# A change to a kernel

A Trainium2 kernel in raw Bass. Each change is traced through the code before it is run; then its result is given, and at the end why.

## The inputs

The reference program's inputs, by name, type and shape:

~~~text
L0_attn_x: float32 [32, 256, 128]
L0_attn_wq: float32 [128, 1024]
L0_attn_wk_down: float32 [128, 64]
L0_attn_wv_down: float32 [128, 64]
L0_attn_wk_up: float32 [32, 128]
L0_attn_wv_up: float32 [32, 128]
L0_attn_wo: float32 [1024, 128]
L0_ffn_switch_w: float32 [128, 8]
L0_ffn_switch_b: float32 [8]
L0_ffn_w1: float32 [8, 128, 512]
L0_ffn_b1: float32 [8, 512]
L0_ffn_w2: float32 [8, 512, 128]
L0_ffn_b2: float32 [8, 128]
L1_attn_w_qkv: float32 [384, 128]
L1_attn_w_out: float32 [128, 128]
L1_attn_b_out: float32 [128]
L1_ffn_w_gate: int32 [384, 128]
L1_ffn_w_up: int32 [384, 128]
L1_ffn_w_down: int32 [128, 384]
L2_attn_ln_gamma: float32 [128]
L2_attn_ln_beta: float32 [128]
L2_attn_W_in: float32 [128, 512]
L2_attn_b_in: float32 [512]
L2_attn_conv_w: float32 [256, 3]
L2_attn_conv_b: float32 [256]
L2_attn_W_delta: float32 [256, 256]
L2_attn_b_delta: float32 [256]
L2_attn_W_out: float32 [256, 128]
L2_attn_b_out: float32 [128]
L2_ffn_W1: float32 [8, 512, 128]
L2_ffn_b1: float32 [8, 512]
L2_ffn_W2: float32 [8, 128, 512]
L2_ffn_b2: float32 [8, 128]
L3_attn_w_in: float32 [256, 128]
L3_attn_b_in: float32 [256]
L3_attn_w_a: float32 [128, 1, 32]
L3_attn_b_a: float32 [128]
L3_attn_w_b: float32 [128, 1, 32]
L3_attn_b_b: float32 [128]
L3_attn_w_out: float32 [128, 256]
L3_attn_b_out: float32 [128]
L3_ffn_wqkv: float32 [2, 128, 1536]
L3_ffn_q_scale: float32 [2, 64]
L3_ffn_k_scale: float32 [2, 64]
L3_ffn_wo: float32 [2, 512, 128]
L3_ffn_ln_g: float32 [2, 128]
L3_ffn_ln_b: float32 [2, 128]
L3_ffn_w1: float32 [2, 128, 682]
L3_ffn_b1: float32 [2, 682]
L3_ffn_w2: float32 [2, 341, 128]
L3_ffn_b2: float32 [2, 128]
~~~

## The kernel

This version passes the check below. Parts that the changes do not touch are left out, as marked.

~~~python
from contextlib import ExitStack
import numpy as np
import concourse.bass as bass
from concourse import mybir
# ... lines 5 to 10 stand in the diff
P = 128
B, T = 32, 256
N = B * T
C = 512
ROUNDS = N // (2 * C)
PAIRS = B // 2
EPS = 1e-5
NEG = -3.0e38
PRIME = 64
HEADS, N_KV, LAT = 8, 2, 32
# ... lines 21 to 27 left out
QKV = 3 * HEADS * DH
BLK = 32
class Step:
    def __init__(self, sem, by):
        self.sem, self.by, self.base, self.per = sem, by, by * PRIME, 0
        self.inc = (sem, by)
    def at(self, i, n=0):
        first = self.base + (n + 1) * self.by
        return (self.sem, i * (self.per * self.by) + first)
class Stage:
    def __init__(self, rounds, early=(), **per):
        self.rounds, self.early, self.per = rounds, early, per
    def __enter__(self):
        for name, per in self.per.items():
            STEPS[name].per = per
            STEPS[name].base += (name in self.early) * per * STEPS[name].by
    def __exit__(self, *_):
        for name, per in self.per.items():
            STEPS[name].base += self.rounds * per * STEPS[name].by
            STEPS[name].per = 0
STEPS = {}
NUMBER = []
# ... lines 50 to 59 stand in the diff
def cols(i, u, width, parts=2):
    return bass.ds(i * (parts * width) + u * width, width)
def build(nc, a, out):
    ctx = ExitStack()
    with ctx:
        def keep(name, shape, dt=F32):
            return ctx.enter_context(nc.sbuf_tensor(name, shape, dt))
        STEPS.clear()
        NUMBER.clear()
        for n in COMPUTE:
            STEPS[n] = Step(ctx.enter_context(nc.semaphore(n)), 1)
        for n in MOVES:
            STEPS[n] = Step(ctx.enter_context(nc.semaphore(n)), 16)
        for n in POOL_MOVES:
            STEPS[n] = Step(ctx.enter_context(nc.semaphore(n)), 16)
            STEPS[n].base = 0
        m = {
            "x": keep("x_res", [P, N]),
            "xn": keep("xn", [P, N + T]),
            "s": keep("s_branch", [P, N]),
            "ident": keep("ident", [P, P]),
            "mean": keep("mean_matrix", [P, P]),
            "causal": keep("causal", [P, 2, T]),
            "band": keep("band", [P, 2, T]),
            "eps": keep("eps", [P, 1]),
            "half": keep("minus_half", [P, 16]),
        }
        ps = ctx.enter_context(nc.psum_tensor("banks", [P, 8, C], F32))
        start(nc, m, a)
        layer_norm(nc, ps, m, m["x"], m["xn"])
        latent_attention(nc, ps, m, a)
        experts(nc, ps, m, a)
        layer_norm(nc, ps, m, m["x"], m["xn"])
        linear_attention(nc, ps, m, a)
        integer_ffn(nc, ps, m, a)
        layer_norm(nc, ps, m, m["x"], m["xn"])
        layer_norm(nc, ps, m, m["xn"], m["s"], (a["L2_attn_ln_gamma"], a["L2_attn_ln_beta"]))
        scan_mixer(nc, ps, m, a)
        grouped_ffn(nc, ps, m, a)
        layer_norm(nc, ps, m, m["x"], m["xn"])
# ... lines 100 to 106 left out
def on_chip(nc, mem):
    NUMBER.append(len(NUMBER))
    return lambda name, *shape, dt=F32: mem.enter_context(nc.sbuf_tensor(f"{name}_{NUMBER[-1]}", list(shape), dt))
def bank(ps, n, *shape):
    size = int(np.prod(shape))
    v = ps[:, n, 0:size]
    if len(shape) == 1:
        return v
    names = "abc"[:len(shape)]
    return v.rearrange(f"p ({' '.join(names)}) -> p {' '.join(names)}", **dict(zip(names[1:], shape[1:])))
def start(nc, m, a):
    S = STEPS
    with nc.Block() as block:
        @block.sync
        def _(sp):
            for step in [step for step in S.values() if step.base]:
                sp.sem_inc(step.sem, step.base)
        @block.gpsimd
        def _(pool):
            pool.memset(m["ident"][:], 0.0).then_inc(S["g1"].sem, 1)
# ... lines 127 to 135 left out
            for qb in range(2):
                pool.affine_select(out=m["causal"][:, qb, :], in_=m["causal"][:, qb, :], compare_op=ALU.is_ge,
                                   fill=NEG, base=qb * P, pattern=[[-1, T]], channel_multiplier=1)
                last = pool.affine_select(out=m["band"][:, qb, :], in_=m["band"][:, qb, :], compare_op=ALU.is_ge,
# ... lines 140 to 148 left out
    S = STEPS
    with nc.Block() as block:
        @block.sync
        def _(sp):
            for dst, src in pairs:
                sp.dma_start(dst, src).then_inc(S["loaded"].sem, 16)
            sp.wait_ge(S["loaded"].sem, S["loaded"].base + 16 * len(pairs))
# ... lines 156 to 159 left out
    S = STEPS
# ... lines 161 to 163 left out
        with Stage(R, silu=2, weighed=2, added=2), nc.Block() as block:
            @block.scalar
            def _(act):
                act.preload_act_table_set("silu_and_others")
                with act.Fori(0, R) as i:
                    for u in range(2):
                        act.wait_ge(*S["added"].at(i, u - 2))
                        act.wait_ge(S["first"].sem, PRIME)
                        act.activation(gate[:, u], m["xn"][:, cols(i, u, C)], ACT.Silu).then_inc(*S["silu"].inc)
            @block.vector
            def _(dve):
                with dve.Fori(0, R) as i:
                    for u in range(2):
                        add_gated(dve, m, gate, i, u)
            @block.sync
            def _(sp):
                with sp.Fori(0, R) as i:
                    for u in range(2):
                        sp.wait_ge(*S["added"].at(i, u))
                        sp.wait_ge(S["first"].sem, PRIME)
                        sp.dma_start(out[:, cols(i, u, C)], m["x"][:, cols(i, u, C)]).then_inc(S["stored"].sem, 16)
                sp.wait_ge(S["stored"].sem, 16 * (PRIME + 2 * R))
def add_gated(dve, m, gate, i, u):
    S = STEPS
# ... lines 188 to 192 left out
def layer_norm(nc, ps, m, src, dst, affine=None, shifted=False):
    S, W = STEPS, 4
    R = N // (W * C)
    with ExitStack() as mem:
        buf = on_chip(nc, mem)
# ... lines 198 to 206 left out
        with Stage(R, mean=W, centered=W, squared=W, variance=W, logged=W, deviation=W, scaled=W, normed=W,
                   copied=W), nc.Block() as block:
            @block.gpsimd
            def _(pool):
                if shifted:
                    pool.memset(hs[:], 0.0).then_inc(S["first"].sem, 1)
                    pool.wait_ge(S["first"].sem, S["first"].base + 1)
                    with pool.Fori(0, R) as i:
                        for u in range(W):
                            shift_in(pool, hs[:, u], src, i, u, C, S["centered"].at(i, u - W), W)
# ... lines 217 to 272 left out
def shift_in(pool, dst, src, i, u, width, free, parts=2, first=None):
    S = STEPS
    seqs = width // T
    pool.wait_ge(*free)
    pool.wait_ge(S["first"].sem, PRIME)
    for b in range(seqs):
        at = (i * (parts * width) + u * width if first is None else first) + b * T
        pool.tensor_copy(dst[0:64, b, :], src[0:64, bass.ds(at, T)])
        last = pool.tensor_copy(dst[64:128, b, 1:T], src[64:128, bass.ds(at, T - 1)])
    last.then_inc(*S["copied"].inc)
UNITS = [(u, qb, par, pp) for u in range(2) for qb in range(2) for par in range(2) for pp in range(2)]
TURN, MIX = 2, 4
STEPS_T = MIX + 19
def heads_of(pp, par):
    return [(a, 2 * pp + a, 2 * (2 * pp + a) + par) for a in range(2)]
def pass_over(eng, name, n, count):
    if count:
        eng.wait_ge(*STEPS[name].at(-1, n - 1))
        eng.sem_inc(STEPS[name].sem, count)
def first_ones(eng, name, events, made, make, first=0):
    skipped = 0
    for n, x in enumerate(events):
        if made(x):
            pass_over(eng, name, first + n - skipped, skipped)
            skipped = 0
            make(x)
        else:
            skipped += 1
    pass_over(eng, name, first + len(events) - skipped, skipped)
class Core:
    def __init__(self, nc, ps, m, mem, mask, scale, dv, k_tile, v_at):
        buf = on_chip(nc, mem)
        self.ps, self.m, self.mask, self.scale, self.dv, self.k_tile, self.v_at = ps, m, mask, scale, dv, k_tile, v_at
        self.tiles = 4 if dv == DH else 2
        self.qt = buf("qt", P, 2, 4, T)
        self.kt = buf("kt", P, 2, self.tiles, T)
        self.v = buf("v_tok", P, 2, 2, HEADS * DH if dv == DH else N_KV * LAT)
        self.pr = buf("probs", P, 4, 2, T)
        self.nm = buf("minus_max", P, 4, 2)
        self.pt = buf("probs_t", P, 2, C)
        self.sums = buf("row_sums", P, 2, 2, HEADS)
        self.rs = buf("inv_sums", P, 2, 2, HEADS)
        self.o = buf("attended_tok", P, 2, HEADS * dv)
    def pe_step(self, pe, i, t, ready):
        S, ps = STEPS, self.ps
        if t < 16:
            u, qb, par, pp = UNITS[t]
            rows, nk = slice(64 * par, 64 * par + 64), P * (qb + 1)
# ... lines 321 to 329 left out
        if 0 <= n < 16:
            u, qb, par, pp = UNITS[n]
# ... lines 332 to 337 left out
            mm.then_inc(*S["turned"].inc)
        n = t - MIX
        if 0 <= n < 16:
            u, qb, par, pp = UNITS[n]
            pe.wait_ge(*S["turned_sb"].at(i, n))
            if n % 4 == 0:
                pe.wait_ge(*S["attended"].at(i, n // 4 - 2))
# ... lines 345 to 350 left out
            mm.then_inc(*S["mixed"].inc)
    def act_step(self, act, i, t):
        S, ps = STEPS, self.ps
        if t < 16:
            u, qb, par, pp = UNITS[t]
            nk = P * (qb + 1)
            act.wait_ge(*S["rowmax"].at(i, t))
            if t % 4 == 0:
                act.wait_ge(*S["attended"].at(i, t // 4 - 4))
            for a, tile, head in heads_of(pp, par):
                scores = self.pr[:, t % 4, a, 0:nk]
                last = act.activation(scores, scores, ACT.Exp, bias=self.nm[:, t % 4, a:a + 1],
                                      accum_out=self.sums[:, u, qb, head:head + 1])
            last.then_inc(*S["exps"].inc)
        n = t - TURN
        if 0 <= n < 16:
            qb = UNITS[n][1]
            act.wait_ge(*S["turned"].at(i, n))
            act.wait_ge(*S["mixed"].at(i, n - 2))
            nk = P * (qb + 1)
            act.activation(self.pt[:, n % 2].rearrange("p (a k) -> p a k", a=2)[:, :, 0:nk],
                           bank(ps, 2 + n % 2, 2, T)[:, :, 0:nk], ACT.Copy).then_inc(*S["turned_sb"].inc)
    def dve_step(self, dve, i, t):
        S, ps = STEPS, self.ps
        if t < 16:
            u, qb, par, pp = UNITS[t]
            nk = P * (qb + 1)
            dve.wait_ge(*S["scores"].at(i, t))
            dve.wait_ge(*S["turned"].at(i, t - 4))
            dve.scalar_tensor_tensor(self.pr[:, t % 4, :, 0:nk], bank(ps, t % 2, 2, T)[:, :, 0:nk], self.scale,
                                     self.mask[:, qb:qb + 1, 0:nk].to_broadcast([P, 2, nk]), ALU.mult, ALU.add)\
                .then_inc(*S["masked"].inc)
            dve.wait_ge(*S["masked"].at(i, t))
            dve.tensor_reduce(self.nm[:, t % 4, :], self.pr[:, t % 4, :, 0:nk], AX.X, ALU.max, negate=True)\
                .then_inc(*S["rowmax"].inc)
        n = t - MIX - 1
        if 0 <= n < 16 and n % 4 == 3:
            u, qb = UNITS[n][0:2]
            dve.wait_ge(*S["mixed"].at(i, n))
            dve.reciprocal(self.rs[:, u, qb], self.sums[:, u, qb]).then_inc(*S["rowsum"].inc)
            dve.wait_ge(*S["rowsum"].at(i, n // 4))
            dve.wait_ge(*S["projected"].at(*self.o_read(i, n // 4)))
            dve.tensor_tensor(self.o[:, qb].rearrange("p (h d) -> p h d", h=HEADS),
                              bank(ps, 4 + qb, HEADS, self.dv),
# ... lines 395 to 414 stand in the diff
                    pe.matmul(ps[:, 0, h * LAT:(h + 1) * LAT], wqt[:, h], wkut[:], start=True, stop=True)
                for h in range(HEADS):
                    mm = pe.matmul(ps[32 * (h % 4):32 * (h % 4) + 32, 1, (h // 4) * P:(h // 4 + 1) * P], wvut[:],
                                   wo[:, h], start=True, stop=True)
# ... lines 419 to 529 stand in the diff
        sorted_x = nc.dram_tensor("sorted_x", [(TILES + 8) * P, P], F32).ap()
        sorted_y = nc.dram_tensor("sorted_y", [TILES * P, P], F32).ap()
        up_w, down_w = buf("w1b1", P, EXPERTS, FF0 + FT0), buf("w2b2", P, EXPERTS, FF0 + P)
        sw, sb = buf("switch_w", P, EXPERTS), buf("switch_b", P, EXPERTS)
        r = {"lg": buf("logits", P, TOK, EXPERTS), "prob": buf("prob", P, TOK), "zeros": buf("zero_rows", P, 8, P),
             "pos": buf("row_of_token", P, TOK, dt=U32), "tile": buf("expert_of_tile", P, TILES + 8, dt=I32)}
        load(nc, [(up_w[:, e, 0:FF0], a["L0_ffn_w1"][e]) for e in range(EXPERTS)]
             + [(down_w[:, e, 0:FF0].rearrange("p (f d) -> p f d", d=P),
# ... lines 538 to 546 left out
def tile_rows(dram, first, count):
    return dram[:].rearrange("(t p) d -> p t d", p=P)[:, bass.ds(first, count), :]
def router_logits(nc, ps, m, r, sw, sb, sorted_x):
    S, R = STEPS, ROUNDS
    with ExitStack() as mem:
        xf = on_chip(nc, mem)("xf", P, 2, C)
        copied = ["copied", "normed"]
        with Stage(R, copied=1, normed=1, projected=2, v1=2), nc.Block() as block:
            @block.gpsimd
            def _(pool):
                pool.memset(r["zeros"][:], 0.0).then_inc(S["g5"].sem, 1)
                pool.wait_ge(S["g5"].sem, S["g5"].base + 1)
                for k in range(TILES // 8 + 1):
                    pool.dma_start(tile_rows(sorted_x, 8 * k, 8), r["zeros"][:]).then_inc(*S[f"moved{k % 2}"].inc)
                with pool.Fori(0, R) as i:
                    pool.wait_ge(*S["projected"].at(i, -2))
                    pool.wait_ge(S["first"].sem, PRIME)
                    pool.tensor_copy(xf[:, 0], m["xn"][:, cols(i, 0, C)]).then_inc(*S["copied"].inc)
            @block.scalar
            def _(act):
                with act.Fori(0, R) as i:
                    act.wait_ge(*S["projected"].at(i, -1))
                    act.wait_ge(S["first"].sem, PRIME)
                    act.activation(xf[:, 1], m["xn"][:, cols(i, 1, C)], ACT.Copy).then_inc(*S["normed"].inc)
            @block.tensor
            def _(pe):
                with pe.Fori(0, R) as i:
                    for u in range(2):
                        pe.wait_ge(*S[copied[u]].at(i, 0))
                        pe.wait_ge(*S["v1"].at(i, u - 2))
                        for k in range(4):
                            mm = pe.matmul(ps[:, u, 8 * k:8 * k + 8], xf[:, u, k * P:(k + 1) * P], sw[:],
                                           start=True, stop=True)
                        mm.then_inc(*S["projected"].inc)
            @block.vector
            def _(dve):
                with dve.Fori(0, R) as i:
                    for u in range(2):
                        dve.wait_ge(*S["projected"].at(i, u))
                        dve.tensor_tensor(r["lg"][:, bass.ds(i * 8 + 4 * u, 4), :], bank(ps, u, 4, EXPERTS),
                                          sb[:].unsqueeze(1).to_broadcast([P, 4, EXPERTS]), ALU.add)\
                            .then_inc(*S["v1"].inc)
# ... lines 589 to 591 left out
def route(nc, ps, r):
    S = STEPS
    E = EXPERTS
    with ExitStack() as mem:
        buf = on_chip(nc, mem)
# ... lines 597 to 599 left out
        before, ones = buf("before", P, P), buf("ones", P, E * TOK)
        mx, oh, ex, big = buf("top", P, TOK), buf("chosen", P, TOK, E), buf("ex", P, TOK, E), buf("first_top", P, TOK)
        cnt, cum, pos = buf("count", P, E, TOK), buf("cum_count", P, E, TOK), buf("pos", P, E, TOK)
        ends, tiles, rows, adj = buf("row_ends", P, E + 1), buf("tile_ends", P, E + 1), buf("rows", P, E), buf("adj", P, E)
# ... lines 604 to 607 left out
        with Stage(1, v1=25, a1=1, m1=1), nc.Block() as block:
# ... lines 609 to 622 left out
            def _(pe):
                pe.wait_ge(S["g5"].sem, S["g5"].base + 2)
                pe.wait_ge(*S["v1"].at(0, 4))
                flat = oh[:].rearrange("p k e -> p (k e)")
                pe.matmul(ps[:, 2, :], before[:], flat, start=True, stop=True)
                pe.matmul(ps[:, 3, :], ones[:, 0:P], flat, start=True, stop=True).then_inc(*S["m1"].inc)
            @block.scalar
            def _(act):
                act.wait_ge(*S["v1"].at(0, 1))
                act.activation(ex[:], lg[:], ACT.Exp).then_inc(*S["a1"].inc)
# ... lines 633 to 694 left out
def scatter_tokens(nc, ps, m, r, sorted_x):
    S, R = STEPS, ROUNDS
    with ExitStack() as mem:
        buf = on_chip(nc, mem)
        xf, rows, idx = buf("xf", P, 2, C), buf("token_rows", P, 2, C), buf("row_idx", P, 2, 4, dt=U32)
        with Stage(R, copied=2, turned=2, turned_sb=2, g1=2, g2=2, moved0=4, moved1=4), nc.Block() as block:
            @block.scalar
            def _(act):
                with act.Fori(0, R) as i:
                    for u in range(2):
                        act.wait_ge(*S["turned"].at(i, u - 2))
                        act.wait_ge(S["first"].sem, PRIME)
                        act.activation(xf[:, u], m["xn"][:, cols(i, u, C)], ACT.Copy).then_inc(*S["copied"].inc)
            @block.tensor
            def _(pe):
                with pe.Fori(0, R) as i:
                    for u in range(2):
                        pe.wait_ge(*S["copied"].at(i, u))
                        pe.wait_ge(*S["turned_sb"].at(i, u - 2))
                        for k in range(4):
                            mm = pe.transpose(ps[:, u, k * P:(k + 1) * P], xf[:, u, k * P:(k + 1) * P], m["ident"][:])
                        mm.then_inc(*S["turned"].inc)
            @block.vector
            def _(dve):
                with dve.Fori(0, R) as i:
                    for u in range(2):
                        dve.wait_ge(*S["turned"].at(i, u))
                        dve.wait_ge(*S[f"moved{u}"].at(i, -1))
                        dve.tensor_copy(rows[:, u], ps[:, u]).then_inc(*S["turned_sb"].inc)
# ... lines 724 to 730 left out
                        pool.wait_ge(S["first"].sem, PRIME)
# ... lines 732 to 734 left out
                        pool.sem_inc(S["g2"].sem, 1)
# ... lines 736 to 742 left out
    S = STEPS
    R, LAG = TILES // 8, 2
    with ExitStack() as mem:
        buf = on_chip(nc, mem)
# ... lines 747 to 749 left out
        with Stage(R, made, turned=2, copied=2, up=8, gated=8, act_a=8, down=8, added=8, g1=8, g2=8, fetched0=1,
                   fetched1=1, stored0=1, stored1=1), nc.Block() as block:
# ... lines 752 to 758 left out
                        sp.wait_ge(S["first"].sem, PRIME)
                        sp.dma_start(tile_rows(sorted_y, i * 8 + 4 * u, 4), ys[:, u]).then_inc(*S[f"stored{u}"].inc)
                        sp.wait_ge(*S["turned"].at(i, u - 1))
                        sp.wait_ge(S["first"].sem, PRIME)
# ... lines 763 to 801 left out
            def _(pool):
                with pool.Fori(0, R) as i:
                    for n in range(8):
                        e = pool.value_load(r["tile"][0:1, bass.ds(i * 8 + n, 1)], min_val=0, max_val=EXPERTS - 1)
                        pool.wait_ge(*S["added"].at(i, n - 4))
                        pool.wait_ge(S["first"].sem, PRIME)
                        pool.tensor_copy(w2[:, n % 4], down_w[:, bass.ds(e, 1), :].rearrange("p a b -> p (a b)"))\
                            .then_inc(*S["g2"].inc)
# ... lines 810 to 813 left out
                act.wait_ge(S["first"].sem, PRIME)
# ... lines 815 to 829 left out
                dve.tensor_copy(xt[:, 1 - event], ps[:, 0]).then_inc(*S["copied"].inc)
# ... lines 831 to 834 left out
                dve.tensor_copy(xt[:, 0], ps[:, 0]).then_inc(*S["copied"].inc)
# ... lines 836 to 855 left out
    S, R = STEPS, ROUNDS
    with ExitStack() as mem:
        buf = on_chip(nc, mem)
        yg, idx, gate = buf("rows_got", P, 2, 4, P), buf("row_idx", P, 2, 4, dt=U32), buf("gate", P, 2, C)
        with Stage(R, g1=2, g2=2, moved0=4, moved1=4, v1=2, silu=2, turned=2, weighed=2, added=2), \
# ... lines 861 to 866 left out
                        pool.wait_ge(S["first"].sem, PRIME)
# ... lines 868 to 870 left out
                        pool.sem_inc(S["g2"].sem, 1)
# ... lines 872 to 876 left out
            def _(act):
                act.preload_act_table_set("silu_and_others")
                with act.Fori(0, R) as i:
                    for u in range(2):
                        act.wait_ge(*S["v1"].at(i, u))
                        act.activation(yg[:, u], yg[:, u], ACT.Silu).then_inc(*S["silu"].inc)
            @block.tensor
            def _(pe):
                with pe.Fori(0, R) as i:
                    for u in range(2):
                        pe.wait_ge(*S["silu"].at(i, u))
                        pe.wait_ge(*S["weighed"].at(i, u - 2))
                        for k in range(4):
                            mm = pe.transpose(ps[:, u, k * P:(k + 1) * P], yg[:, u, k], m["ident"][:])
                        mm.then_inc(*S["turned"].inc)
# ... lines 892 to 906 left out
def linear_attention(nc, ps, m, a):
    S = STEPS
    with ExitStack() as mem:
        buf = on_chip(nc, mem)
        wq, wout, bout, blocks = buf("wqkv1", P, 3 * P), buf("wout1", P, P), buf("bout1", P, 1), buf("blocks", P, P)
        xf, ks, kx, kp = buf("xf", P, 2, T), buf("k_min", P, 2, 2, P), buf("k_exp", P, 2, 2, P), buf("k_phi", P, 2, 2, P)
        va = buf("v_one", P, 2, 2, P + 1)
        qs, qx, qp = buf("q_min", P, 2, T), buf("q_exp", P, 2, T), buf("q_phi", P, 2, T)
        kv, kd = buf("kv_heads", P, 2, P), buf("k_heads", P, 2, P)
        z, y = buf("z_inv", P, 2, T), buf("y1", P, 2, T)
        load(nc, [(wq[:], a["L1_attn_w_qkv"]), (wout[:], a["L1_attn_w_out"]), (bout[:], column(a["L1_attn_b_out"]))])
        with Stage(PAIRS, copied=2, projected=2, m1=2, m2=2, m3=2, m4=2, v1=2, v2=2, v3=2, v4=2, v5=2, v6=2, v7=2,
# ... lines 919 to 935 left out
                        pool.wait_ge(S["first"].sem, PRIME)
                        pool.tensor_copy(xf[:, u], m["xn"][:, cols(i, u, T)]).then_inc(*S["copied"].inc)
# ... lines 938 to 985 left out
                        act.wait_ge(S["first"].sem, PRIME)
# ... lines 987 to 989 left out
            def _(dve):
                dve.wait_ge(S["g5"].sem, S["g5"].base + 3)
                with dve.Fori(0, PAIRS) as i:
                    for u in range(2):
                        k_ps = bank(ps, u, 2, 2, P)[:, :, 0]
# ... lines 995 to 1000 left out
                    for u in range(2):
                        k_ps = bank(ps, u, 2, 2, P)[:, :, 0]
# ... lines 1003 to 1024 left out
def integer_ffn(nc, ps, m, a):
    S, R = STEPS, ROUNDS
    FT = HID1 // P
    with ExitStack() as mem:
        buf = on_chip(nc, mem)
# ... lines 1030 to 1035 left out
        with Stage(R, up=2 * FT, act_a=2 * FT, gated=2 * FT, m1=2 * FT, silu=2, weighed=2, added=2), nc.Block() as block:
# ... lines 1037 to 1083 left out
def scan_mixer(nc, ps, m, a):
    S, R = STEPS, ROUNDS
    IT = INNER // P
    with ExitStack() as mem:
        buf = on_chip(nc, mem)
# ... lines 1089 to 1107 left out
        def rounds(eng, mine, front, turn):
# ... lines 1109 to 1119 left out
        with Stage(R, FRONT, m4=2, v7=4, v8=4, v9=4, added=2, **{n: 4 for n in FRONT}), nc.Block() as block:
# ... lines 1121 to 1154 left out
            def _(act):
                act.preload_act_table_set("sigmoid_and_others")
                act.wait_ge(S["g5"].sem, S["g5"].base + 1)
                def front(i, k):
                    for q in range(IT):
# ... lines 1160 to 1162 left out
                        act.activation(vp[:, slot(k, q), :, TAPS2 - 1:], bank(ps, q, 2, T), ACT.Identity,
                                       bias=bin_[:, q:q + 1]).then_inc(*S["a1"].inc)
# ... lines 1165 to 1191 left out
                        pool.tensor_tensor(bb[:, h], val[:, h], bb[:, h], ALU.subtract).then_inc(*S["g2"].inc)
# ... lines 1193 to 1253 left out
def grouped_ffn(nc, ps, m, a):
    S = STEPS
    R = GROUPS // 2
    IT = INTER // P
    with ExitStack() as mem:
        buf = on_chip(nc, mem)
# ... lines 1260 to 1263 left out
        with Stage(R, fetched0=4, fetched1=4, m1=2, v1=2, m2=4, silu=4, weighed=4, added=4), nc.Block() as block:
# ... lines 1265 to 1276 left out
                            sp.wait_ge(S["first"].sem, PRIME)
# ... lines 1278 to 1298 left out
            def _(act):
                act.preload_act_table_set("silu_and_others")
                with act.Fori(0, R) as i:
                    for k in range(4):
                        act.wait_ge(*S["m2"].at(i, k))
                        act.wait_ge(*S["added"].at(i, k - 2))
                        act.activation(gate[:, k % 2], ps[:, 2 + k % 2, :], ACT.Silu, bias=bc[:, k // 2:k // 2 + 1])\
                            .then_inc(*S["silu"].inc)
# ... lines 1307 to 1322 left out
    S = STEPS
# ... lines 1324 to 1327 left out
        buf = on_chip(nc, mem)
# ... lines 1329 to 1335 left out
            def _(dve):
                dve.memset(toep[:, 0], 0.0)
                dve.memset(zt[:], 0.0).then_inc(S["g5"].sem, 1)
            @block.gpsimd
            def _(pool):
                pool.memset(toep[:, 1], 0.0).then_inc(S["g5"].sem, 1)
# ... lines 1342 to 1345 left out
        W = 3 * BLK
# ... lines 1347 to 1355 left out
        with Stage(R, m1=8, a1=8, v1=8, m2=8, v2=8, a2=4, v3=4, v4=8, m3=4, a3=4), nc.Block() as block:
# ... lines 1357 to 1394 left out
                        act.wait_ge(S["first"].sem, PRIME)
# ... lines 1396 to 1430 left out
    S = STEPS
    QW = HEADS * DH
    with ExitStack() as mem:
        buf = on_chip(nc, mem)
# ... lines 1435 to 1437 left out
        st, tw, ot = buf("qk_rot", P, 2, 2 * QW), buf("qk_cross", P, 2, 2 * QW), buf("ot", P, 4, T)
        ss, rn = buf("sumsq", P, 2, 16), buf("rnorm", P, 2, 16)
        core = Core(nc, ps, m, mem, m["band"], 8.0, DH, lambda tile: tile, lambda head: head * DH)
# ... lines 1441 to 1443 left out
        when = {t: [] for t in range(STEPS_T)}
        for first, r in ((0, 2), (10, 0)):
# ... lines 1446 to 1458 left out
        order = [x for t in range(STEPS_T) for x in when[t]]
        early = lambda x: x[0] in ("q", "k", "v", "qt", "kt") and x[1] < 2
        at = {x: n for n, x in enumerate(order)}
# ... lines 1462 to 1467 left out
        core.o_read = lambda i, w: (i, at["ot", w - 2] if w >= 2 else at["ot", w + 2] - len(order))
# ... lines 1469 to 1513 left out
        with Stage(PAIRS, made, copied=2, projected=len(order), freed_act=len(by_act), freed_dve=len(by_dve), squared=4,
                   sumsq=4, rnorm=4, v1=4, straight=4, crossed=4, rotated=4, unit=4, **CORE), nc.Block() as block:
# ... lines 1516 to 1545 left out
                    pool.tensor_tensor(rn[:, r % 2], rn[:, r % 2], m["half"][:], ALU.pow).then_inc(*S["rnorm"].inc)
# ... lines 1547 to 1565 left out
            def _(pe):
                first_ones(pe, "projected", order, early, lambda x: pe_event(pe, -1, x))
                with pe.Fori(0, PAIRS) as i:
                    for t in range(STEPS_T):
                        core.pe_step(pe, i, t, lambda i, u: [freed(i, at[x, 2 * u + 1] - (0 if u else len(order)))
                                                             for x in ("kt", "v")])
                        for x in when[t]:
                            pe_event(pe, i, x)
# ... lines 1574 to 1620 left out
                dve.tensor_tensor(st[:, r % 2], st[:, r % 2], tw[:, r % 2], ALU.add).then_inc(*S["rotated"].inc)
# ... lines 1622 to 1646 left out
    S, R = STEPS, ROUNDS
    FT = 3
    with ExitStack() as mem:
        buf = on_chip(nc, mem)
# ... lines 1651 to 1654 left out
        with Stage(R, up=2 * FT, act_a=2 * FT, gated=2 * FT, m1=2 * FT, added=2), nc.Block() as block:
# ... lines 1656 to 1675 left out
            def _(act):
                act.preload_act_table_set("gelu_and_others")
                with act.Fori(0, R) as i:
                    for h in range(2 * FT):
                        act.wait_ge(*S["up"].at(i, h))
                        act.wait_ge(*S["gated"].at(i, h - 2))
                        act.activation(gg[:, h % 2], ps[:, 2 * (h % 2) + 1, :], ACT.Gelu,
                                       bias=b1[:, 1, h % FT:h % FT + 1]).then_inc(*S["act_a"].inc)
# ... lines 1684 to 1697 left out
    half = np.arange(0, DH, 2, dtype=np.float32)
# ... lines 1699 to 1741 left out
~~~

## The check

Each version is built for the chip and then run in the instruction-level simulator with its race detector on. The run must end, and the outputs must be finite and agree with the reference within bounds. A version can fail by a data race, a semaphore race, a deadlock, NaN or inf, wrong values, a read of memory that it has not written, or a refusal by the build. The simulator fills memory that was never written with NaN and refuses most reads of bytes that still belong to an earlier tile.

## Change 1, to the kernel above

~~~diff
--- before.py
+++ after.py
@@ -5,6 +5,7 @@
 F32 = mybir.dt.float32
 I32 = mybir.dt.int32
 U32 = mybir.dt.uint32
+BF16 = mybir.dt.bfloat16
 ALU = mybir.AluOpType
 ACT = mybir.ActivationFunctionType
 AX = mybir.AxisListType
@@ -50,10 +51,11 @@
 COMPUTE = [
     "mean", "centered", "squared", "variance", "deviation", "logged", "scaled", "normed", "copied",
     "projected", "freed_act", "freed_dve", "scores", "masked", "rowmax", "exps", "turned", "turned_sb",
-    "mixed", "rowsum", "attended", "table", "sumsq", "rnorm", "straight", "crossed", "rotated", "unit",
+    "mixed", "rowsum", "widened", "attended", "table", "sumsq", "rnorm", "straight", "crossed", "rotated", "unit",
     "up", "act_a", "act_b", "gated", "down", "silu", "weighed", "added", "prep", "prep_sb",
     "m1", "m2", "m3", "m4", "v1", "v2", "v3", "v4", "v5", "v6", "v7", "v8", "v9", "a1", "a2", "a3",
     "a4", "g1", "g2", "g3", "g4", "g5", "t_add", "first",
+    "spread", "spread_sb", "q_ps", "q_sb", "k_ps", "k_sb", "v_ps", "v_sb", "o_ps", "o_sb",
 ]
 MOVES = ["loaded", "stored", "fetched0", "fetched1", "stored0", "stored1"]
 POOL_MOVES = ["moved0", "moved1"]
@@ -395,20 +397,34 @@
                               self.rs[:, u, qb].unsqueeze(2).to_broadcast([P, HEADS, self.dv]), ALU.mult)\
                 .then_inc(*S["attended"].inc)
 CORE = dict(scores=16, masked=16, rowmax=16, exps=16, turned=16, turned_sb=16, mixed=16, rowsum=4, attended=4)
+def rounds_of(eng, rounds, lead, tail, body):
+    for i in range(-lead, 1):
+        body(i)
+    with eng.Fori(1, rounds - 1) as i:
+        body(i)
+    for i in range(rounds - 1, rounds + tail):
+        body(i)
+def there(i, n, per, rounds):
+    return not isinstance(i, int) or 0 <= i * per + n < rounds * per
 def latent_attention(nc, ps, m, a):
     S = STEPS
+    W = 3 * P
     with ExitStack() as mem:
         buf = on_chip(nc, mem)
         wqt, wkut, wvut, wo = buf("wqt", P, HEADS, P), buf("wkut", P, LAT), buf("wvut", P, LAT), buf("wo0", P, HEADS, P)
         wkd, wvd = buf("wkd", P, N_KV * LAT), buf("wvd", P, N_KV * LAT)
-        wq, wk, wv = buf("wq_lat", P, HEADS, 64), buf("wk_lat", P, N_KV, 2, 64), buf("wo_lat", P, 2, P)
-        xf, ot = buf("xf", P, 2, T), buf("ot", P, 2, 2, T)
-        core = Core(nc, ps, m, mem, m["causal"], float(P) ** -0.5, LAT, lambda tile: tile // 2,
-                    lambda head: head // 4 * LAT)
+        wq, wk, wv = buf("wq_lat", P, 2, P), buf("wk_lat", P, 2, 4, LAT), buf("wo_lat", P, 2, P)
+        xf = buf("xf", P, 2, T)
+        qt, kt, v = buf("qt", P, 2, 2, T), buf("kt", P, 2, 2, T), buf("v_tok", P, 2, 2, N_KV * LAT)
+        pr, nm, pt = buf("probs", P, 2, 2, W), buf("minus_max", P, 2, 2, 2), buf("probs_t", P, 4, 2, W)
+        sums, rs = buf("row_sums", P, 2, 2, HEADS), buf("inv_sums", P, 2, HEADS)
+        wide = buf("inv_wide", P, 2, HEADS * LAT)
+        rt, ot = buf("inv_spread", P, 2 * T), buf("ot", P, 2, T)
+        hide, one = buf("hide", P, 3, P, dt=BF16), buf("ident_bf", P, P, dt=BF16)
         load(nc, [(wqt[:], a["L0_attn_wq"]), (wkut[:], a["L0_attn_wk_up"]), (wvut[:], a["L0_attn_wv_up"]),
                   (wo[:], a["L0_attn_wo"].rearrange("(h d) o -> d h o", d=P)),
                   (wkd[:], a["L0_attn_wk_down"]), (wvd[:], a["L0_attn_wv_down"])])
-        with Stage(1, prep=1, prep_sb=2), nc.Block() as block:
+        with Stage(1, prep=1, prep_sb=1), nc.Block() as block:
             @block.tensor
             def _(pe):
                 for h in range(HEADS):
@@ -419,111 +435,197 @@
                 mm.then_inc(*S["prep"].inc)
             @block.vector
             def _(dve):
-                dve.memset(wq[:], 0.0)
-                dve.memset(wk[:], 0.0).then_inc(*S["prep_sb"].inc)
-                dve.wait_ge(*S["prep_sb"].at(0, 0))
+                for qb in range(2):
+                    dve.tensor_copy(hide[:, qb:1 + 2 * qb], m["causal"][:, qb, 0:(qb + 1) * P].rearrange("p (k t) -> p k t", t=P))
+                dve.tensor_copy(one[:], m["ident"][:])
+                for c in range(2):
+                    dve.tensor_copy(wk[:, c], wkd[:, c * LAT:(c + 1) * LAT].unsqueeze(1).to_broadcast([P, 4, LAT]))
                 dve.wait_ge(*S["prep"].at(0, 0))
-                dve.tensor_copy(wq[:, :, 0:LAT], bank(ps, 0, HEADS, LAT))
-                dve.tensor_copy(wv[:], bank(ps, 1, 2, P))
-                for half in range(2):
-                    last = dve.tensor_copy(wk[:, :, half, 0:LAT], wkd[:].rearrange("p (k l) -> p k l", k=N_KV))
-                last.then_inc(*S["prep_sb"].inc)
-        when = {t: [] for t in range(STEPS_T)}
-        for k in range(4):
-            when[2 + k].append((1, k))
-            when[10 + k].append((0, k))
-        for u in range(2):
-            when[8 * u + 12].append((u, 4))
-            when[8 * u + MIX + 10].append((u, 5))
-        order = [x for t in range(STEPS_T) for x in when[t]]
-        at = {x: n for n, x in enumerate(order)}
-        PER = len(order)
-        core.o_read = lambda i, w: (i, at[0, 4] if w >= 2 else at[1, 4] - PER)
-        early = lambda x: x[0] == 0 and x[1] < 4
-        def pe_part(pe, i, x):
-            u, k = x
-            e = at[x]
-            o = ps[:, 6 + e % 2]
-            pe.wait_ge(*S["freed_dve"].at(i, e - 2))
-            if k < 2:
-                if k == 0:
-                    pe.wait_ge(*S["copied"].at(i, 1 - u))
-                for tile in range(2):
-                    mm = pe.matmul(o[:, tile * T:(tile + 1) * T],
-                                   wq[:, 2 * (2 * k + tile):2 * (2 * k + tile) + 2].rearrange("p h l -> p (h l)"),
-                                   xf[:, u], start=True, stop=True)
-            elif k == 2:
-                for kv in range(N_KV):
-                    mm = pe.matmul(o[:, kv * T:(kv + 1) * T], wk[:, kv].rearrange("p h l -> p (h l)"),
-                                   xf[:, u], start=True, stop=True)
-            elif k == 3:
-                for tb in range(2):
-                    mm = pe.matmul(o[:, tb * 64:(tb + 1) * 64], xf[:, u, tb * P:(tb + 1) * P], wvd[:],
-                                   start=True, stop=True)
-            elif k == 4:
-                pe.wait_ge(*S["attended"].at(i, 2 * u + 1))
-                for c in range(2):
-                    for qb in range(2):
-                        mm = pe.transpose(o[:, (2 * c + qb) * P:(2 * c + qb + 1) * P],
-                                          core.o[:, qb, c * P:(c + 1) * P], m["ident"][:])
-            else:
-                pe.wait_ge(*S["freed_dve"].at(i, at[u, 4]))
-                for c in range(2):
-                    mm = pe.matmul(o[:, 0:T], wv[:, c], ot[:, u, c], start=(c == 0), stop=(c == 1))
-            mm.then_inc(*S["projected"].inc)
-        def dve_part(dve, i, x):
-            u, k = x
-            dve.wait_ge(*S["projected"].at(i, at[x]))
-            if k == 0:
-                dve.wait_ge(*S["scores"].at(i, -1 if u else 7))
-            if k == 3:
-                dve.wait_ge(*S["mixed"].at(i, -1 if u else 7))
-            src = ps[:, 6 + at[x] % 2]
-            if k < 2:
-                last = dve.tensor_copy(core.qt[:, u, 2 * k:2 * k + 2].rearrange("p a t -> p (a t)"), src)
-            elif k == 2:
-                last = dve.tensor_copy(core.kt[:, u].rearrange("p a t -> p (a t)"), src)
-            elif k == 3:
-                last = dve.tensor_copy(core.v[:, u].rearrange("p a t -> p (a t)"), src[:, 0:P])
-            elif k == 4:
-                last = dve.tensor_copy(ot[:, u].rearrange("p a t -> p (a t)"), src)
-            else:
-                last = dve.tensor_copy(m["s"][:, cols(i, u, T)], src[:, 0:T])
-            last.then_inc(*S["freed_dve"].inc)
-        with Stage(PAIRS, ["copied", "projected", "freed_dve"], copied=2, projected=PER, freed_dve=PER, **CORE), \
-                nc.Block() as block:
+                dve.tensor_scalar(wq[:].rearrange("p c l -> p (c l)"), ps[:, 0, 0:2 * P], float(P) ** -0.5, None,
+                                  ALU.mult)
+                dve.tensor_copy(wv[:], bank(ps, 1, 2, P)).then_inc(*S["prep_sb"].inc)
+        def here(i, n, per):
+            return there(i, n, per, PAIRS)
+        def pe_scores(pe, i, j):
+            u, c, s = j % 8 // 4, j % 4 // 2, j % 2
+            pe.wait_ge(*S["exps"].at(i, j - 2))
+            if j % 4 == 0:
+                pe.wait_ge(*S["k_sb"].at(i, j // 4))
+                pe.wait_ge(*S["q_sb"].at(i, j // 4))
+            b0 = 2 * s
+            for e in range(2):
+                pe.matmul(ps[:, b0 + e, 0:W], one[:], hide[:].rearrange("p k t -> p (k t)"), start=True, stop=False)
+            for e in range(2):
+                rows = slice(32 * (2 * s + e), 32 * (2 * s + e) + 32)
+                pe.matmul(ps[:, b0 + e, P:W], qt[rows, u, c, P:T], kt[rows, u, c, :], start=False, stop=False)
+            for e in range(2):
+                rows = slice(32 * (2 * s + e), 32 * (2 * s + e) + 32)
+                mm = pe.matmul(ps[:, b0 + e, 0:P], qt[rows, u, c, 0:P], kt[rows, u, c, 0:P], start=False, stop=True)
+            mm.then_inc(*S["scores"].inc)
+        def pe_turn(pe, i, j):
+            pe.wait_ge(*S["exps"].at(i, j))
+            pe.wait_ge(*S["turned_sb"].at(i, j - 1))
+            for e in range(2):
+                for k in range(3):
+                    mm = pe.transpose(ps[:, 4 + e, k * P:(k + 1) * P], pr[:, j % 2, e, k * P:(k + 1) * P], m["ident"][:])
+            mm.then_inc(*S["turned"].inc)
+        def pe_mix(pe, i, g):
+            u, c = g % 4 // 2, g % 2
+            pe.wait_ge(*S["turned_sb"].at(i, 2 * g + 1))
+            pe.wait_ge(*S["v_sb"].at(i, g // 2))
+            if c == 0:
+                pe.wait_ge(*S["attended"].at(i, g // 2 - 1))
+            for kb in range(2):
+                for r in range(4):
+                    mm = pe.matmul(ps[32 * r:32 * r + 32, 6, c * T + kb * P:(c + 1) * T], v[:, u, kb, c * LAT:(c + 1) * LAT],
+                                   pt[:, (2 * g + r // 2) % 4, r % 2, kb * T:T + kb * P], start=(kb == 0), stop=(kb == 1))
+            mm.then_inc(*S["mixed"].inc)
+        def pe_spread(pe, i, n):
+            pe.wait_ge(*S["widened"].at(i, n))
+            if here(i, n + 2, 2):
+                pe.wait_ge(*S["k_sb"].at(i, n + 2))
+            for c in range(2):
+                for qb in range(2):
+                    mm = pe.transpose(ps[:, 7, (2 * c + qb) * P:(2 * c + qb + 1) * P],
+                                      wide[:, qb, c * P:(c + 1) * P], m["ident"][:])
+            mm.then_inc(*S["spread"].inc)
+        def pe_project(pe, i, n, w, name):
+            for c in range(2):
+                mm = pe.matmul(ps[:, 7, c * T:(c + 1) * T], w(c), xf[:, n % 2], start=True, stop=True)
+            mm.then_inc(*S[name].inc)
+        def pe_out(pe, i, n):
+            pe.wait_ge(*S["attended"].at(i, n))
+            for c in range(2):
+                mm = pe.matmul(ps[:, 7, 0:T], wv[:, c], ot[:, c], start=(c == 0), stop=(c == 1))
+            mm.then_inc(*S["o_ps"].inc)
+        def pe_v(pe, i, n):
+            for tb in range(2):
+                mm = pe.matmul(ps[:, 7, T + tb * 64:T + (tb + 1) * 64], xf[:, n % 2, tb * P:(tb + 1) * P], wvd[:],
+                               start=True, stop=True)
+            mm.then_inc(*S["v_ps"].inc)
+        names = dict(copied=2, scores=8, rowmax=8, exps=8, turned=8, turned_sb=8, mixed=4, rowsum=2, widened=2, g2=2, spread=2,
+                     spread_sb=2, attended=2, q_ps=2, q_sb=2, k_ps=2, k_sb=2, v_ps=2, v_sb=2, o_ps=2, o_sb=2)
+        with Stage(PAIRS, **names), nc.Block() as block:
+            @block.tensor
+            def _(pe):
+                def body(i):
+                    for t in range(8):
+                        u, at = t // 4, t % 4
+                        if here(i, t + 1, 8):
+                            pe_scores(pe, i, t + 1)
+                        if here(i, t - 1, 8):
+                            pe_turn(pe, i, t - 1)
+                        if t % 2 and here(i, (t - 3) // 2, 4):
+                            pe_mix(pe, i, (t - 3) // 2)
+                        if at == 0 and here(i, u - 1, 2):
+                            pe_spread(pe, i, u - 1)
+                        if at == 1 and here(i, u + 1, 2):
+                            pe.wait_ge(*S["k_sb"].at(i, u + 1))
+                            pe.wait_ge(*S["spread_sb"].at(i, u - 1))
+                            pe_project(pe, i, u + 1, lambda c: wq[:, c], "q_ps")
+                        if at == 2:
+                            pe.wait_ge(*S["q_sb"].at(i, u + 1 if here(i, u + 1, 2) else u))
+                            if here(i, u - 1, 2):
+                                pe_out(pe, i, u - 1)
+                            if here(i, u + 1, 2):
+                                pe_v(pe, i, u + 1)
+                        if at == 3 and here(i, u + 2, 2):
+                            pe.wait_ge(*S["o_sb"].at(i, u - 1))
+                            pe.wait_ge(*S["v_sb"].at(i, u + 1))
+                            pe.wait_ge(*S["copied"].at(i, u + 2))
+                            pe_project(pe, i, u + 2, lambda c: wk[:, c].rearrange("p r l -> p (r l)"), "k_ps")
+                rounds_of(pe, PAIRS, 1, 1, body)
             @block.gpsimd
             def _(pool):
-                pass_over(pool, "copied", 0, 1)
-                pool.tensor_copy(xf[:, 0], m["xn"][:, 0:T]).then_inc(*S["copied"].inc)
-                with pool.Fori(0, PAIRS) as i:
-                    for u in (1, 0):
-                        pool.wait_ge(*S["projected"].at(i, at[u, 3] - PER))
-                        pool.wait_ge(S["first"].sem, PRIME)
-                        at_u = bass.ds(i * (2 * T) + (T if u else 2 * T), T)
-                        pool.tensor_copy(xf[:, u], m["xn"][:, at_u]).then_inc(*S["copied"].inc)
-            @block.tensor
-            def _(pe):
-                first_ones(pe, "projected", order, early, lambda x: pe_part(pe, -1, x))
-                with pe.Fori(0, PAIRS) as i:
-                    for t in range(STEPS_T):
-                        core.pe_step(pe, i, t, lambda i, u: [S["freed_dve"].at(i, at[u, 3] - (0 if u else PER))])
-                        for x in when[t]:
-                            pe_part(pe, i, x)
+                def body(i):
+                    for u in range(2):
+                        if here(i, u - 1, 2):
+                            pool.wait_ge(*S["rowsum"].at(i, u - 1))
+                            pool.wait_ge(*S["spread"].at(i, u - 2))
+                            pool.sem_inc(S["g2"].sem, 1)
+                            pool.tensor_copy(wide[:].rearrange("p q (h l) -> p (q h) l", l=LAT),
+                                             rs[:].rearrange("p q h -> p (q h)").unsqueeze(2)
+                                             .to_broadcast([P, 2 * HEADS, LAT])).then_inc(*S["widened"].inc)
+                        if here(i, u + 2, 2):
+                            pool.wait_ge(*S["v_ps"].at(i, u))
+                            pool.wait_ge(S["first"].sem, PRIME)
+                            pool.tensor_copy(xf[:, u], m["xn"][:, bass.ds((i * 2 + u + 2) * T, T)]).then_inc(*S["copied"].inc)
+                rounds_of(pool, PAIRS, 1, 1, body)
             @block.scalar
             def _(act):
                 act.preload_act_table_set("exp_and_others")
-                with act.Fori(0, PAIRS) as i:
-                    for t in range(STEPS_T):
-                        core.act_step(act, i, t)
+                def exps(i, j):
+                    u, c, s = j % 8 // 4, j % 4 // 2, j % 2
+                    act.wait_ge(*S["rowmax"].at(i, j))
+                    act.wait_ge(*S["turned"].at(i, j - 2))
+                    if j % 4 == 0:
+                        act.wait_ge(*S["rowsum"].at(i, j // 4 - 2))
+                    for e in range(2):
+                        head = 4 * c + 2 * s + e
+                        for qb in range(2):
+                            span = slice(qb * P, P + qb * T)
+                            last = act.activation(pr[:, j % 2, e, span], ps[:, 2 * s + e, span], ACT.Exp,
+                                                  bias=nm[:, s, qb, e:e + 1], accum_out=sums[:, u, qb, head:head + 1])
+                    last.then_inc(*S["exps"].inc)
+                def body(i):
+                    for t in range(8):
+                        u, at = t // 4, t % 4
+                        if here(i, t, 8):
+                            exps(i, t)
+                        if at == 0 and here(i, u - 1, 2):
+                            act.wait_ge(*S["spread"].at(i, u - 1))
+                            act.wait_ge(*S["attended"].at(i, u - 2))
+                            act.activation(rt[:], ps[:, 7], ACT.Copy).then_inc(*S["spread_sb"].inc)
+                        if at == 1 and here(i, u + 1, 2):
+                            act.wait_ge(*S["q_ps"].at(i, u + 1))
+                            act.wait_ge(*S["scores"].at(i, 4 * u - 1))
+                            act.activation(qt[:, 1 - u], bank(ps, 7, 2, T), ACT.Copy).then_inc(*S["q_sb"].inc)
+                        if at == 2:
+                            if here(i, u - 1, 2):
+                                act.wait_ge(*S["o_ps"].at(i, u - 1))
+                            if here(i, u + 1, 2):
+                                act.wait_ge(*S["v_ps"].at(i, u + 1))
+                                act.wait_ge(*S["mixed"].at(i, 2 * u - 1))
+                                act.activation(v[:, 1 - u], ps[:, 7, T:T + P].rearrange("p (t l) -> p t l", t=2),
+                                               ACT.Copy).then_inc(*S["v_sb"].inc)
+                            if here(i, u - 1, 2):
+                                act.wait_ge(S["first"].sem, PRIME)
+                                act.activation(m["s"][:, bass.ds((i * 2 + u - 1) * T, T)], ps[:, 7, 0:T], ACT.Copy)\
+                                    .then_inc(*S["o_sb"].inc)
+                rounds_of(act, PAIRS, 1, 1, body)
             @block.vector
             def _(dve):
-                first_ones(dve, "freed_dve", order, early, lambda x: dve_part(dve, -1, x))
-                with dve.Fori(0, PAIRS) as i:
-                    for t in range(STEPS_T):
-                        core.dve_step(dve, i, t)
-                        for x in when[t]:
-                            dve_part(dve, i, x)
+                def rowmax(i, j):
+                    s = j % 2
+                    dve.wait_ge(*S["scores"].at(i, j))
+                    dve.wait_ge(*S["exps"].at(i, j - 2))
+                    dve.tensor_reduce(nm[:, s, 0], ps[:, 2 * s:2 * s + 2, 0:P], AX.X, ALU.max, negate=True)
+                    dve.tensor_reduce(nm[:, s, 1], ps[:, 2 * s:2 * s + 2, P:W], AX.X, ALU.max, negate=True)\
+                        .then_inc(*S["rowmax"].inc)
+                def body(i):
+                    for t in range(8):
+                        u, at = t // 4, t % 4
+                        if at == 0 and here(i, u - 1, 2):
+                            dve.wait_ge(*S["exps"].at(i, t - 1))
+                            dve.wait_ge(*S["widened"].at(i, u - 2))
+                            dve.reciprocal(rs[:], sums[:, 1 - u]).then_inc(*S["rowsum"].inc)
+                        if at == 2 and here(i, u - 1, 2):
+                            dve.wait_ge(*S["mixed"].at(i, 2 * u - 1))
+                            dve.wait_ge(*S["spread_sb"].at(i, u - 1))
+                            dve.wait_ge(*S["o_ps"].at(i, u - 2))
+                            dve.tensor_tensor(ot[:], bank(ps, 6, 2, T), rt[:].rearrange("p (c t) -> p c t", c=2), ALU.mult)\
+                                .then_inc(*S["attended"].inc)
+                        if here(i, t + 1, 8):
+                            rowmax(i, t + 1)
+                        if here(i, t - 1, 8):
+                            dve.wait_ge(*S["turned"].at(i, t - 1))
+                            dve.wait_ge(*S["mixed"].at(i, (t - 5) // 2))
+                            dve.tensor_copy(pt[:, (t - 1) % 4], ps[:, 4:6, 0:W]).then_inc(*S["turned_sb"].inc)
+                        if at == 3 and here(i, u + 2, 2):
+                            dve.wait_ge(*S["k_ps"].at(i, u + 2))
+                            dve.wait_ge(*S["scores"].at(i, t))
+                            dve.tensor_copy(kt[:, u], bank(ps, 7, 2, T)).then_inc(*S["k_sb"].inc)
+                rounds_of(dve, PAIRS, 1, 1, body)
 def experts(nc, ps, m, a):
     with ExitStack() as mem:
         buf = on_chip(nc, mem)
~~~

### Trace

1. Hunks in order.
 - Hunk 1 adds the name `BF16`.
 - Hunk 2 adds `widened` and ten names from `spread` to `o_sb` to `COMPUTE`. Each gets a semaphore with step 1 and base 64.
 - Hunk 3 adds `rounds_of` and `there`. It replaces the weights and working tiles of `latent_attention`: new `qt`, `kt`, `v`, `pr`, `nm`, `pt`, `sums`, `rs`, `wide`, `rt`, `ot`, `hide`, `one`. The prep stage becomes `prep_sb=1`.
 - Hunk 4 rewrites the prep copies and replaces the `Core` pipeline by a software pipeline. Banks 0 to 3 hold scores, 4 and 5 the transposes, 6 the mix. Bank 7 holds, in turn, spread, q, out with v, and k. `Stage(PAIRS, **names)` carries the counts.

2. Prep stage. `hide[:, qb:1 + 2 * qb]` is block 0 for qb=0 and blocks 1 and 2 for qb=1. The sources have 128 and 256 columns, so shapes match and all 384 columns are written. `wk[:, c]` takes 32 columns repeated 4 times. `wq` takes 256 columns of bank 0 and `wv` takes bank 1, both after `dve.wait_ge(*S["prep"].at(0, 0))`. No wait inside the stage names `prep_sb`; its one increment matches its declared count. The first reads of `wq`, `wk`, `one` and `hide` come in the next Block.

3. Scores. Does the mask survive the PSUM flags? `pe.matmul(ps[:, b0 + e, 0:W], one[:], ..., start=True, stop=False)` clears the bank's bits and sets them on columns 0 to 383. The two later matmuls with `start=False` hit columns 128 to 383 and 0 to 127, where the bits are set, so they add. The Trainium skill's PSUM page states exactly that add-where-set rule. The row slices start at 0, 32, 64 or 96, and each bank receives only one such row tile after the full-array matmul, which uses all the rows. The value -3.0e38 fits bf16's range. Masked entries stay finite and exponentiate to 0.

4. Reuse of score banks. `pe.wait_ge(*S["exps"].at(i, j - 2))` covers the ACT read of banks 2s and 2s+1. The matching `exps` waited for `rowmax`, so the DVE read is covered too. `nm[:, s]` is rewritten after `exps` j-2, and `pr[:, j % 2]` after `turned` j-2. Those three closings hold for each j.

5. Transposes and mix. DVE copies banks 4 and 5 into `pt[:, (t - 1) % 4]` with j=t-1, after `mixed` at (j-4)//2. For j=4 that is g=0, the reader of slots 0 and 1. `pe_mix` at kb=0 covers all 256 columns with start=True; kb=1 covers the last 128. The c=1 start clears bits over c=0's columns, but that group is already complete and its data stays. DVE's read of bank 6 waits `mixed` 2u-1, and PE's next c=0 waits `attended`.

6. Bank 7, steady trip i=5, u=0. PE spreads n=9 after `k_sb` 11. It projects q(11) after `spread_sb` 9. It then writes out(9) and v(11) after `q_sb` 11. It projects k(12) after `o_sb` 9 and `v_sb` 11. ACT waits both `o_ps` 9 and `v_ps` 11 before touching columns of the bank, so it never reads while PE writes. The cycle is closed by those waits.

7. Prologue. `rounds_of(..., 1, 1, body)` runs i=-1 and 0, loops 1 to 14, then runs 15 and 16. At i=-1, u=0, at=3, event 0 of k is made after `copied` 0. At i=-1, u=1, q(0) and then v(0) follow; at t=7, `pe_scores(pe, -1, 8)` waits `k_sb` and `q_sb` at index 0. All other waits there have negative indices, at values no more than base, and every base is primed by `sp.sem_inc(step.sem, step.base)`. The prologue runs.

8. Tail, spread(31) at i=16, u=0. `here(16, 1, 2)` gives 33 < 32, false, so the `k_sb` wait is skipped. Is the earlier ACT read of out(30) ordered? ACT copies out(30) at t=6 of i=15 and runs exps 127 at t=7. `rowsum` 31 waits exps 127, `widened` follows `rowsum`, and PE waits `widened`. The chain orders it.

9. Tail, at=2 on PE. The line is `pe.wait_ge(*S["q_sb"].at(i, u + 1 if here(i, u + 1, 2) else u))`, and it sits directly under `if at == 2:`, with no guard of its own. What value does it ask for in each trip?
 - i=-1, u=0: index -2, value 64-1=63, met.
 - i=-1, u=1: index 0, value 65, met by q(0).
 - i=15, u=0: `here(15, 1, 2)` is 31 < 32, true; index 31, value 64+32=96.
 - i=15, u=1: false, so n=1; index 31, value 96 again.
 - i=16, u=0: `here(16, 1, 2)` false, so n=0. `at` returns 16*2+64+1=97.

10. Who can raise `q_sb` to 97? Its only increment is the ACT copy `qt[:, 1 - u]` under `if at == 1 and here(i, u + 1, 2)`. Over all trips that admits indices 0 (i=-1, u=1) to 31 (i=15, u=0), 32 increments. With 64 primed, the final value is 96. PE's `q_ps` has the same guard, and no later code can run, because PE has not left the Block. The wait for 97 never passes.

11. What stands still then? PE stops at i=16, t=2 before `pe_out(pe, 16, -1)`, that is out(31). ACT waits `o_ps` index 31 at its at=2. DVE's last work, `attended` 31, needs `o_ps` 30, `mixed` 63 and `spread_sb` 31, all made before PE's stop: mix 63 falls at t=1 of i=16. PE and ACT hang regardless of timing. Even without out(31), the u=1 trip would ask for index 33.

12. Remaining places. `xf[:, u]` is refilled after `v_ps` u, PE's last reader. `kt[:, u]` waits `scores` t=4u+3, `qt[:, 1 - u]` waits `scores` 4u-1, and `v[:, 1 - u]` waits `mixed` 2u-1. `wide` waits `spread` u-2, `rs` waits `widened` u-2, and `ot` waits `o_ps` u-2. The `g2` increments number 32 and match `g2=2`. Pool touches only SBUF. No earlier race shows, and the new tiles are small beside the removed `Core` tiles.

13. Weighing. One fault was found: the unguarded `q_sb` wait in the drain trip asks for 97 where only 96 can exist. It is certain on every schedule. No race or build refusal was found on the way to it. The forecast is that the run hangs in the last trip of the latent attention.

Verdict before the run: it deadlocks (chance of passing: 3 in 100).

### Result

The version deadlocked.

~~~text
DeadlockException: Deadlock detected!
simulate(): machine quiescent with 5 timeline(s) still parked — deadlock:
  The program has branches, so an instruction said to be still to come may never run.
  Core 0: PE is stuck at I-1156 (EventSemaphore, just before kernel.py:499): q_sb (Sem166) is 96 and must be >= 97. Everything found on this core that adds to it has run; SP I-118 (EventSemaphore) is the last in program order.
  Core 0: SP is stuck at I-1817 (EventSemaphore, just before kernel.py:156): barrier_Pool_Activation_PE_DVE_SP_release (Sem97) is 0 and must be >= 1. PL I-1820 (EventSemaphore) would add 4, but comes 1 instruction after I-1819, where PL is stuck; 34 more instructions would add to it.
  Core 0: DVE is stuck at I-1815 (EventSemaphore, just after kernel.py:616): barrier_Pool_Activation_PE_DVE_SP_release (Sem97) is 0 and must be >= 1. PL I-1820 (EventSemaphore) would add 4, but comes 1 instruction after I-1819, where PL is stuck; 34 more instructions would add to it.
  Core 0: PL is stuck at I-1819 (EventSemaphore, just after kernel.py:546): barrier_Pool_Activation_PE_DVE_SP_gather (Sem96) is 2 and must be >= 4. ACT I-1810 (Drain, just after kernel.py:593) would add 1, but comes 3 instructions after I-1521, where ACT is stuck; 137 more instructions would add to it.
  Core 0: ACT is stuck at I-1521 (EventSemaphore, just before kernel.py:593): o_ps (Sem171) is 95 and must be >= 96. PE I-1158 (Matmult, kernel.py:499) would add 1, but comes 2 instructions after I-1156, where PE is stuck.
~~~

## Trying a fix

Steps 9 and 10 already found this: PE's unguarded `q_sb` wait asks for 97 in the drain trip, where only 96 can exist. The message shows PE with exactly these numbers; ACT's `o_ps`, 95 against 96, is step 11's consequence. The other stuck engines wait at barriers.

~~~diff
--- before.py
+++ after.py
@@ -525,5 +525,6 @@
                             pe_project(pe, i, u + 1, lambda c: wq[:, c], "q_ps")
                         if at == 2:
-                            pe.wait_ge(*S["q_sb"].at(i, u + 1 if here(i, u + 1, 2) else u))
+                            if here(i, u + 1, 2):
+                                pe.wait_ge(*S["q_sb"].at(i, u + 1))
                             if here(i, u - 1, 2):
                                 pe_out(pe, i, u - 1)
~~~

The wait now exists exactly where `q_ps` is made, so its largest value is 96, which the last copy reaches. For i=15, u=1 the dropped wait only repeated 96. For i=16, `pe_out` still waits `attended` 31, which follows `spread_sb` 31, so bank 7 has been read. Increment counts stay equal to the declared ones. The remaining risk is a race or a wrong value that the hang hid, though a recount of the layouts and waits finds none. Chance of passing: 87 in 100.

The patched version passed the check.

The run confirms that 96 suffices and that no race or wrong value lay behind the hang; the patched version was not run on a chip. The patch cures the fault: the impossible wait is gone and no order is added. It also drops the wait at i=-1, u=0, for 63, which the forecast does not name; the base of 64 already met it. Nothing of the change is given up, and no other place needs mending.

## Why change 1 failed

The rule, from the code: a wait can ask for no more than the primed base plus the increments that guarded trips make. Where the producer's guard is false, the wait has to be skipped or has to ask for a value that is reached all the same. Before the change no such drain trip existed: the loop was `pe.Fori(0, PAIRS)`, its trips made their events without a guard, and its waits named events of the same trip, of earlier trips or of the prologue. A chip would hang too, since no instruction supplies the missing increment.

The trace in hindsight. The verdict of the trace was right. Steps 9 and 10 decided it, and step 11's stall of ACT matches the message too.

Step 7, "All other waits there have negative indices": false. At i=-1, u=1, PE also waits for `v_sb` 0 and `copied` 1, both met by events of the prologue. The prologue does run, as `o_ps` at 95 shows.

Step 12, "the new tiles are small beside the removed `Core` tiles": false. The new working tiles other than `xf` and the weights come to 35040 bytes per partition, against 27936 for the removed `Core` tiles, or 32032 with the old `ot`. The build went through, so space is closed.

The patched version keeps the other new accesses, so it settles them for the simulator only.

To carry over. When a loop is unrolled into a pipeline with lead and tail trips, compute each wait's target in every lead and tail trip and compare it with the base plus the guarded increments that can be made without passing that wait. A fallback index in a wait needs this as much as the main one.
